# A change to a kernel

A Trainium2 kernel in raw Bass. Each change is traced through the code before it is run; then its result is given, and at the end why.

## The inputs

From the reference program:

~~~python
kernel_name = 'mk_vit_tower_cls_d2_tok_img512_r4_6244b1'
~~~

The reference program's inputs, by name, type and shape:

~~~text
x: float32 [32, 3, 64, 64]
cls_tok: float32 [1, 1, 128]
L0_tok_W: float32 [128, 768]
L0_tok_b: float32 [128]
L0_attn_wq: complex64 [8, 16, 16]
L0_attn_wk: complex64 [8, 16, 16]
L0_attn_wv: complex64 [8, 16, 16]
L0_attn_w1: complex64 [128, 128]
L0_attn_w2: complex64 [128, 128]
L0_attn_gn_scale: float32 [128]
L0_attn_gn_bias: float32 [128]
L0_ffn_gate_w: float32 [8, 128]
L0_ffn_gate_b: float32 [8]
L0_ffn_sw1: float32 [2, 512, 128]
L0_ffn_sb1: float32 [2, 512]
L0_ffn_sw2: float32 [2, 128, 512]
L0_ffn_sb2: float32 [2, 128]
L0_ffn_rw1: float32 [8, 512, 128]
L0_ffn_rb1: float32 [8, 512]
L0_ffn_rw2: float32 [8, 128, 512]
L0_ffn_rb2: float32 [8, 128]
L1_attn_w_qkv: float32 [128, 1536]
L1_attn_b_qkv: float32 [1536]
L1_attn_th1: float32 [8, 8]
L1_attn_th2: float32 [8, 8]
L1_attn_w_out: float32 [512, 128]
L1_attn_b_out: float32 [128]
L1_ffn_Wg: float32 [128, 32]
L1_ffn_W1: float32 [32, 128, 128]
L1_ffn_b1: float32 [32, 128]
L1_ffn_W2: float32 [32, 128, 128]
L1_ffn_b2: float32 [32, 128]
~~~

## The kernel

This version passes the check below. Parts that the changes do not touch are left out, as marked.

~~~python
from contextlib import ExitStack
import numpy as np
import concourse.bass as bass
from concourse import mybir
F32 = mybir.dt.float32
I32 = mybir.dt.int32
U32 = mybir.dt.uint32
F32R = mybir.dt.float32r
BF16 = mybir.dt.bfloat16
ALU = mybir.AluOpType
ACT = mybir.ActivationFunctionType
AX = mybir.AxisListType
B, S, D = 32, 17, 128
T = B * S
IMGS = 7
GT = IMGS * S
G = -(-T // GT)
KC = 6
H, E16 = 8, 16
EA, FF, FC = 10, 512, 4
NS = 2
ER = EA - NS
BS = 128
NB = (2 * T + ER * (BS - 1)) // BS
QUADS = NB // 4
REGION = 1024
REGION_BITS = 10
ROOMS = 64 * BS
RW = D + 4
SPARE = 16 * BS
RING = 3
WRING = 8
NX = 8
STEPS = 4
# ... lines 35 to 42 left out
HALF = T // 2
GRPS = 8
PER = B // GRPS
Q = 32
TP = T + Q - S
BATCH = 2
BATCHES = GRPS // BATCH
A_BANKS = (2, 3, 6, 7)
DOTS_BANK = (0, 1, 0, 1)
OUT_BANK = (0, 3, 0, 3, 0)
FOLD_BANK = (0, 3)
EM = 32
CAP = int(np.ceil(1.25 * 2 * T / EM))
PAIRS = EM // 2
ROOM = 64
TAKEN = 48
WHOLE = 112
WHOLE_LAST = 64
STRIDE = 1024
PIECES = ((0, 2), (2, 8), (8, PAIRS))
# ... lines 63 to 68 stand in the diff
VG_BANKS = (5, 6, 7, 5, 6)
EPS = 1e-5
def rows(g):
    return min(GT, T - g * GT)
def cols(g):
    return slice(g * GT, g * GT + rows(g))
def build(nc, dram, out):
    with ExitStack() as ctx:
        def sb(name, shape, dt=F32):
            return ctx.enter_context(nc.sbuf_tensor(name, shape, dt))
        def sb_in(scope, name, shape, dt=F32):
            return scope.enter_context(nc.sbuf_tensor(name, shape, dt))
        def sem(name):
            return ctx.enter_context(nc.semaphore(name))
        ps = ctx.enter_context(nc.psum_tensor("ps", [128, 8, 512], F32))
        ident = sb("ident", [128, 128])
        gate_w = sb("gate_w", [128, ER])
        gate_b = sb("gate_b", [1, ER])
        iota = sb("iota", [GT, EM])
        route_c = sb("route_c", [GT, STEPS + ER * ER + NX])
# ... lines 89 to 92 left out
        sb2_all = sb("sb2_all", [GT, NS, D])
        pair_ids = sb("pair_ids", [GT, 2 * G], I32)
        spare_row = sb("spare_row", [128, NB], U32)
# ... lines 96 to 99 left out
        b1_cols = sb("b1_cols", [128, NS * FC])
# ... lines 101 to 111 left out
        before = sb("before", [GT, GT], BF16)
# ... lines 113 to 141 left out
        place_of = sb("place_of", [GT, 2, EM])
        slot_rank = sb("slot_rank", [GT, G, 2])
        first_slot = sb("first_slot", [GT, G, 2])
        own_slot = sb("own_slot", [GT, G, 2])
        slot = sb("slot", [GT, G, 2], U32)
        gap = sb("gap", [GT, G, 2])
        gap_sum = sb("gap_sum", [GT, G])
        pair_w2 = sb("pair_w2", [GT, G, 2])
        carried = sb("carried", [GT, G])
# ... lines 151 to 156 stand in the diff
        with ExitStack() as experts0:
            w1_s = sb_in(experts0, "w1_s", [128, NS, FF])
            w2_s = sb_in(experts0, "w2_s", [128, NS, FC, D])
            w_ring = sb_in(experts0, "w_ring", [128, WRING, WIDE])
        m1 = sb("m1", [128, EM, D])
        m2 = sb("m2", [128, EM, D])
        o2_tok = sb("o2_tok", [GT, G, 2, D])
        ymoe = sb("ymoe", [GT, G, D])
        moe_b2 = sb("moe_b2", [128, PAIRS, D])
        xb2 = sb("xb2", [128, PAIRS, RW])
        with ExitStack() as retention:
# ... lines 168 to 173 left out
            w_ret_out = sb_in(retention, "w_ret_out", [128, D])
# ... lines 175 to 179 left out
            centre_w = sb_in(retention, "centre_w", [128, D // 2])
# ... lines 181 to 204 left out
            m_x = sb_in(hidden0, "m_x", [128, H, D])
            w_f = sb_in(hidden0, "w_f", [128, H, D])
        with ExitStack() as attention1:
            keysT = sb_in(attention1, "keysT", [128, H, T])
            heldT = sb_in(attention1, "heldT", [128, H, T])
            xq = sb_in(attention1, "xq", [128, GRPS, D])
            sm_e = sb_in(attention1, "sm_e", [128, GRPS, H, S])
            probsT = sb_in(attention1, "probsT", [128, GRPS, H, Q])
# ... lines 213 to 223 stand in the diff
        loaded, landed = {}, {}
        for names in together:
            shared_sem = sem("ld_" + names[0])
            for n in names:
                loaded[n], landed[n] = shared_sem, 16 * len(names)
        for n in small:
            if n not in loaded:
                loaded[n], landed[n] = sem("ld_" + n), 16
# ... lines 232 to 236 left out
        dve_step = sem("dve_step")
# ... lines 238 to 327 left out
        gap_ready = sem("gap_ready")
        gap_exp = sem("gap_exp")
        scattered2 = sem("scattered2")
        x2_loaded = [sem(f"x2_loaded{p}") for p in range(len(PIECES))]
        x2_turned = sem("x2_turned")
        x2T_ready = sem("x2T_ready")
        up2_done = sem("up2_done")
        hid2_ready = sem("hid2_ready")
        down2_done = sem("down2_done")
# ... lines 337 to 342 stand in the diff
        result_ready = sem("result_ready")
        stored = sem("stored")
        rooms = nc.dram_tensor("rooms", (ROOMS, RW), F32).ap()
        rooms2 = nc.dram_tensor("rooms2", (EM * STRIDE, RW), F32).ap()
        x_rows = nc.dram_tensor("x_rows", (TP, D), F32).ap()
        o_rows = nc.dram_tensor("o_rows", (SPARE + 2 * T, D), F32).ap()
        thresholds = route_c[:, 0:STEPS]
        below = route_c[:, STEPS:STEPS + ER * ER].rearrange("p (a b) -> p a b", a=ER)
        block_step = route_c[:, STEPS + ER * ER:]
# ... lines 352 to 354 left out
        def pair_rows():
            return o_rows[SPARE:, :].rearrange("(t k) d -> t (k d)", k=2)
# ... lines 357 to 369 left out
        def here(eng, *names):
            for n in names:
                eng.wait_ge(loaded[n], landed[n])
# ... lines 373 to 375 left out
        def _(sp):
            def load(name, dst, src):
                sp.dma_start(dst, src).then_inc(loaded[name], 16)
            for c in range(KC):
                sp.dma_start(patchesT[:, c, :], dram["patchesT"][:, c, :]).then_inc(patches_loaded[c], 16)
            load("ident", ident[:], dram["ident"])
            load("w_proj", w_proj[:], dram["w_proj"])
            load("w_vg", w_vg[:], dram["w_vg"])
            load("decay", decay[:], dram["decay"])
            load("centre_w", centre_w[:], dram["centre_w"])
            load("w_ret_out", w_ret_out[:], dram["w_ret_out"])
            for name, tile in (("gate_w", gate_w), ("gate_b", gate_b), ("iota", iota), ("route_c", route_c),
                               ("b1_cols", b1_cols),
                               ("pair_ids", pair_ids), ("spare_row", spare_row)):
                load(name, tile[:], dram[name])
            load("sb2_all", sb2_all[:].rearrange("p e d -> p (e d)"), dram["sb2_all"].partition_broadcast(GT))
            sp.dma_start(w1_s[:], dram["w1_s"]).then_inc(shared_loaded, 16)
            sp.wait_ge(zeroed, 1)
            for at, n in [(e * REGION, 5) for e in range(ER)] + [((ER - 1) * REGION + 5 * BS, 3)]:
                sp.dma_start(rooms[at:at + n * BS, :].rearrange("(p r) d -> p (r d)", p=BS),
                             zeros[:, 0:n * RW]).then_inc(rooms_zero, 16)
            sp.dma_start(w2_s[:], dram["w2_s"]).then_inc(shared_loaded, 16)
            load("b2_all", b2_all[:].rearrange("p e d -> p (e d)"), dram["b2_all"].partition_broadcast(128))
            load("w_t", w_t[:], dram["w_t"])
            load("w_out", w_out[:], dram["w_out"])
            load("th1_q", th1_q[:], dram["th1_q"])
            load("th2_v", th2_v[:], dram["th2_v"])
            load("b_out", b_out[:], dram["b_out"].partition_broadcast(GT))
            load("router_w", router_w[:], dram["router_w"])
            load("moe_b1", moe_b1[:], dram["moe_b1"])
            sp.dma_start(rooms2.rearrange("(e r) d -> e r d", e=EM)[:, 0:TAKEN, :].rearrange("e r d -> e (r d)").rearrange(
                "e (a c) -> e a c", a=12), zeros[0:EM, 0:TAKEN * RW // 12].unsqueeze(1).to_broadcast([EM, 12, TAKEN * RW // 12])
                         ).then_inc(rooms2_zero, 16)
            sp.dma_start(x_rows[T:TP, :], zeros[0:TP - T, 0:D]).then_inc(x_stored, 16)
            for b in range(ER):
                sp.dma_start(w_ring[:, b, :], dram["w_routed"][:, b, :]).then_inc(w_landed[b], 16)
            sp.wait_ge(scattered, 16 * 2 * G)
            for b in range(ER):
                sp.dma_start(xb[:, b, :], rooms[b * REGION:b * REGION + BS, :]).then_inc(xb_loaded[b], 16)
            sp.wait_ge(tables_ready, 2)
            for b in range(ER, NB):
                at = sp.value_load(room_at[0:1, b - ER:b - ER + 1], min_val=0, max_val=ROOMS - BS)
                own = nc.s_assert_within(at >> REGION_BITS, 0, ER - 1,
                                         skip_runtime_bounds_check_because="rows start below ER * REGION")
                sp.wait_ge(block_down, b - WRING + 1)
                sp.dma_start(xb[:, b, :], rooms[bass.ds(at, BS), :]).then_inc(xb_loaded[b - ER], 16)
                sp.dma_start(w_ring[:, b % WRING, :], dram["w_routed"][:, bass.ds(own, 1), :].rearrange(
                    "p a f -> p (a f)")).then_inc(w_landed[b % WRING], 16)
            sp.wait_ge(o_scattered, 16 * NB)
            for g in range(G):
                load_main(sp, o_tok, o_loaded[g], g)
            for g in range(G):
                sp.wait_ge(xn_ready, 2 * G + g + 1)
                sp.dma_start(x_rows[g * GT:g * GT + rows(g), :], xn[0:rows(g), g, :]).then_inc(x_stored, 16)
# ... lines 430 to 435 stand in the diff
                sp.dma_start(moe_b2[ROOM * half:ROOM * half + ROOM].rearrange("p j d -> p (j d)"),
                             dram["moe_b2"][half].partition_broadcast(ROOM)).then_inc(moe_b2_loaded, 16)
            expert_rows = rooms2.rearrange("(j two r) d -> two r j d", two=2, r=STRIDE)
            sp.wait_ge(xb2_zero, 1)
            sp.wait_ge(scattered2, 16 * 2 * G)
            for p, (first, past_) in enumerate(PIECES):
# ... lines 442 to 448 stand in the diff
            for g in (0, 2):
                sp.wait_ge(result_ready, g + 1)
                sp.dma_start(out[g * GT:g * GT + rows(g), :], ymoe[0:rows(g), g, :]).then_inc(stored, 16)
            sp.wait_ge(result_ready, G)
            sp.dma_start(out[LAST * GT:LAST * GT + WHOLE_LAST, :], ymoe[0:WHOLE_LAST, LAST, :]).then_inc(stored, 16)
            sp.wait_ge(stored, 16 * (G + 1))
        @blk.gpsimd
        def _(pool):
            def load(name, dst, src):
                pool.dma_start(dst, src).then_inc(loaded[name], 16)
# ... lines 459 to 472 left out
            load("embed_rows", embed_rows[:], dram["embed_rows"])
            load("embed_ind", embed_ind[:], dram["embed_ind"])
            load("parity", parity[:], dram["parity"])
# ... lines 476 to 482 left out
            load("gn_scale", gn_scale[:], dram["gn_scale"].partition_broadcast(GT))
            load("gn_bias", gn_bias[:], dram["gn_bias"].partition_broadcast(GT))
            load("before", before[:], dram["before"])
            load("ones", ones[:], dram["ones"])
            load("room_base", room_base[:], dram["room_base"])
            pool.wait_ge(zeroed, 1)
            rstd(0)
            def gates(g):
                n = rows(g)
                pool.wait_ge(silu_ready, g + 1)
                nc.gpsimd.tensor_tensor(gate_s[0:n, g, :], gate[0:n, g, :], gn_scale[0:n, :],
                                        ALU.mult).then_inc(gates_ready, 1)
                nc.gpsimd.tensor_tensor(gate_o[0:n, g, :], gate[0:n, g, :], gn_bias[0:n, :],
                                        ALU.mult).then_inc(gates_ready, 1)
# ... lines 497 to 513 left out
            here(pool, "gn_scale", "gn_bias")
# ... lines 515 to 517 left out
            here(pool, "pair_ids")
            nc.gpsimd.tensor_copy(xm[:, :, :, D:D + 1].bitcast(I32).rearrange("p g k a -> p (g k) a"),
                                  pair_ids[:].unsqueeze(2)).then_inc(ids_ready, 1)
# ... lines 521 to 536 left out
                        rooms2[:], bass.IndirectOffsetOnAxis(ap=slot[0:n, g, k:k + 1], axis=0),
                        xm[0:n, g, k, :], None).then_inc(scattered2, 16)
            def spread_rows2(j):
                past_ = ROOM + TAKEN
                pool.wait_ge(o2_ready, j + 1)
                nc.gpsimd.indirect_dma_start(
                    o_rows[:], bass.IndirectOffsetOnAxis(ap=result_row2[0:past_, j:j + 1], axis=0),
                    o2_sb[0:past_, j, :], None).then_inc(o2_scattered, 16)
            pool.wait_ge(rooms2_zero, 16)
# ... lines 546 to 552 stand in the diff
            def turn_out(layer, groups=range(G)):
                for g in groups:
                    act.wait_ge(xn_turned, layer * G + g + 1)
                    nc.scalar.copy(xT[:, cols(g)], ps[:, TURN_BANK[layer] + g % 2, 0:rows(g)]).then_inc(xT_ready, 1)
            for c in range(KC):
                act.dma_start(patch_w[:, c, :], dram["patch_w"][:, c, :]).then_inc(patches_loaded[c], 16)
            act.wait_ge(embed_done, 1)
            nc.scalar.copy(embed_tile[:], ps[0:GT, 5, 0:D]).then_inc(rows_out, 1)
            here(act, "w_proj")
# ... lines 562 to 586 left out
            def head_root(g):
                n = rows(g)
                act.wait_ge(gn_inv_ready, g + 1)
                own = slice(g * H, (g + 1) * H)
                nc.scalar.activation(gn_rstd[0:n, own], gn_inv[0:n, own], ACT.Sqrt).then_inc(grstd_ready, 1)
# ... lines 592 to 639 left out
            def first_hidden(u, ups):
                act.wait_ge(up_done, ups)
                at = 256 * (u % 2)
                nc.scalar.activation(hid_s[:, u // FC, u % FC, 0:FRONT], ps[:, FIRST_BANK[u], at:at + FRONT],
                                     ACT.Gelu, bias=b1_cols[:, u:u + 1]).then_inc(hid_ready, 1)
            def rest_hidden(u, ups):
                act.wait_ge(up_done, ups)
                nc.scalar.activation(hid_s[:, u // FC, u % FC, FRONT:T], ps[:, u % 4, 0:T - FRONT],
                                     ACT.Gelu, bias=b1_cols[:, u:u + 1]).then_inc(hid_ready, 1)
# ... lines 649 to 685 left out
            def exponents(b):
                act.wait_ge(dots_read, b + 1)
                own = sm_e[:, BATCH * b:BATCH * b + BATCH]
                nc.scalar.activation(own, own, ACT.Exp).then_inc(sme_ready, 1)
# ... lines 690 to 747 left out
            nc.scalar.activation(gap[:], gap[:], ACT.Exp).then_inc(gap_exp, 1)
            here(act, "moe_b1")
            def rectified(j):
                act.wait_ge(up2_done, j + 1)
                for half in range(2):
                    e = 2 * j + half
                    at = 2 * ROOM * half + ROOM * half
                    nc.scalar.activation(hid2[:, e, :], ps[:, 2 + j % 2, at:at + ROOM],
# ... lines 756 to 762 stand in the diff
            for g in (1, 3):
                act.wait_ge(result_ready, g + 1)
                act.dma_start(out[g * GT:g * GT + rows(g), :], ymoe[0:rows(g), g, :]).then_inc(stored, 16)
            act.wait_ge(result_ready, G)
            act.dma_start(out[LAST * GT + WHOLE_LAST:T, :], ymoe[WHOLE_LAST:rows(LAST), LAST, :]).then_inc(stored, 16)
        @blk.vector
        def _(dve):
            steps = [0]
            def step(ins):
                steps[0] += 1
                ins.then_inc(dve_step, 1)
                dve.wait_ge(dve_step, steps[0])
# ... lines 775 to 780 left out
            def variance(nth, g):
                dve.wait_ge(aggr_ready, nth * G + g + 1)
                nc.vector.tensor_scalar(ln_var[:, g:g + 1], mv[:, g, 1:2], EPS, None,
                                        ALU.add).then_inc(var_ready, 1)
            def normalise(nth, g):
                width = D if nth == 0 else D - 1
                dve.wait_ge(rstd_ready, g + 1 if nth == 0 else 2 * G - BY_ROOT + g + 1)
                nc.vector.tensor_scalar(xn[:, g, 0:width], h[:, g, 0:width], mv[:, g, 0:1], ln_rstd[:, g:g + 1],
                                        ALU.subtract, ALU.mult).then_inc(xn_ready, 1)
# ... lines 790 to 798 left out
            def embedded(g):
                dve.wait_ge(embed_done, g + 2)
                dve.wait_ge(rows_out, 1)
                return nc.vector.tensor_tensor(h[0:rows(g), g, :], ps[0:rows(g), g, 0:D], embed_tile[0:rows(g), :], ALU.add)
            layernorm(0, embedded)
            here(dve, "decay", "parity")
            dve.wait_ge(xT_ready, G)
            for s_ in range(2):
                nc.vector.tensor_scalar(kT[:, s_, :], xT[:, 0:T], parity[:, s_:s_ + 1], None, ALU.mult).then_inc(x_masked, 1)
            dve.wait_ge(proj_done, 2)
            nc.vector.tensor_copy(halves(qT0[:, 1, :]), ps[:, 2:4, 0:HALF]).then_inc(q_out, 1)
            def decayed(g):
# ... lines 811 to 813 left out
                for r in range(4):
                    dve.wait_ge(s_done, 4 * g + r + 1)
                    src = ps[0:n, r, 0:4 * GT].rearrange("p (j a n) -> p j a n", j=2, a=2)[:, :, :, 0:n]
                    nc.vector.tensor_tensor(sd[0:n, g % 2, r, :, :, 0:n], src,
                                            decay[0:n, r, :, 0:n].unsqueeze(2).to_broadcast([n, 2, 2, n]),
                                            ALU.mult).then_inc(s_out, 1)
            def heads(ap):
                return ap.rearrange("p (h e) -> p h e", h=H)
            def head_var(g):
                n = rows(g)
                own = slice(g * H, (g + 1) * H)
                dve.wait_ge(sq_ready, g + 1)
                nc.vector.tensor_reduce(gn_var[0:n, own], sq[0:n, g % 2], AX.X, ALU.add).then_inc(gvar_ready, 1)
                dve.wait_ge(gates_ready, 2 * g + 2)
                nc.vector.tensor_tensor(z[0:n, g, :], ps[0:n, 5, 0:D], gate_s[0:n, g, :],
                                        ALU.mult).then_inc(yc_gated, 1)
                dve.wait_ge(gvar_ready, g + 1)
                nc.vector.reciprocal(gn_inv[0:n, own], gn_var[0:n, own]).then_inc(gn_inv_ready, 1)
            def scale_heads(g):
# ... lines 833 to 835 left out
                nc.vector.tensor_tensor(heads(z[0:n, g, :]), heads(z[0:n, g, :]),
                                        gn_rstd[0:n, g * H:(g + 1) * H].unsqueeze(2).to_broadcast([n, H, E16]),
                                        ALU.mult).then_inc(z_scaled, 1)
            def retained(g):
                n = rows(g)
                dve.wait_ge(ret_done, g + 1)
                nc.vector.tensor_tensor(h[0:n, g, :], ps[0:n, 7, 0:D], h[0:n, g, :], ALU.add).then_inc(h_joined, 1)
# ... lines 843 to 845 left out
            def normalised(g, nth=1):
# ... lines 847 to 850 left out
                nc.vector.tensor_scalar(xm[0:n, g, 0, 0:D], h[0:n, g, :], mv[0:n, g, 0:1], ln_rstd[0:n, g:g + 1],
                                        ALU.subtract, ALU.mult).then_inc(xn_ready, 1)
            def pick(g):
                n = rows(g)
                dve.wait_ge(logits_done, g + 1)
                own = ps[0:n, 2 + g % 2, 0:ER]
                step(nc.vector.max(top8[0:n, g, :], own))
                nc.vector.max_index(top_i[0:n, g, :], top8[0:n, g, :], own).then_inc(picks_ready, 1)
            def mark(g, count):
                n = rows(g)
                own = slice(g, g + count)
                shape = [n, count, 2, ER]
                dve.wait_ge(picks_ready, g + count)
                nc.vector.tensor_tensor(first2[0:n, own], iota[0:n, 0:ER].unsqueeze(1).unsqueeze(1).to_broadcast(shape),
                                        top_i[0:n, own, 0:2].unsqueeze(3).to_broadcast(shape),
                                        ALU.is_equal).then_inc(pick_marked, count)
                dve.wait_ge(pick_marked, g + count)
                nc.vector.tensor_tensor(either[0:n, own], first2[0:n, own, 0, :], first2[0:n, own, 1, :],
                                        ALU.add).then_inc(first2_ready, count)
            def place(g, count):
# ... lines 871 to 875 left out
                with nc.allow_low_precision(reason="whole numbers below 2**24"):
                    nc.vector.tensor_reduce(room[0:n, g:g + count, :].rearrange("p g k -> p (g k)"), room_of[0:n, 0:2 * count],
                                            AX.X, ALU.add).then_inc(room_ready, count)
# ... lines 879 to 945 left out
            with nc.allow_low_precision(reason="whole numbers below 2**24"):
                nc.vector.tensor_reduce(block_of[:], past[:], AX.X, ALU.add).then_inc(tables_ready, 1)
            step(nc.vector.tensor_tensor(room_sum[:], room_sum[:], block_step[0:1], ALU.add))
            nc.vector.tensor_scalar(room_at[:], room_sum[:], float(ROOMS - BS), None, ALU.min).then_inc(tables_ready, 1)
            nc.vector.tensor_tensor(top_e[:], top8[:], top8[:, :, 0:1].to_broadcast([GT, G, 8]),
                                    ALU.subtract).then_inc(top_shifted, 1)
# ... lines 952 to 955 left out
            def shared_joined(g):
                n = rows(g)
                dve.wait_ge(shared_done, g + 1)
                nc.vector.tensor_tensor(h[0:n, g, :], ps[0:n, SHARED_BANKS[g], 0:D], h[0:n, g, :],
                                        ALU.add).then_inc(shared_added, 1)
            def block_biased(b):
                if b < ER:
                    bias = b2_all[:, b, :]
                else:
                    own = dve.value_load(block_of[0:1, b - ER:b - ER + 1], min_val=0, max_val=ER - 1)
                    bias = b2_all[:, bass.ds(own, 1), :].rearrange("p a d -> p (a d)")
                dve.wait_ge(block_down, b + 1)
                nc.vector.tensor_tensor(o_sb[:, b, :], ps[:, 4 + b % 2, 0:D], bias, ALU.add).then_inc(block_out, 1)
            here(dve, "w_t", "th1_q", "th2_v", "w_out")
            nc.vector.tensor_tensor(w_t[:, :, 0:D - 1], w_t[:, :, 0:D - 1], w_t[:, :, D - 1:D].to_broadcast([128, 12, D - 1]),
                                    ALU.subtract).then_inc(w_centred, 1)
# ... lines 972 to 983 left out
            def score_weights(c):
                nc.vector.tensor_tensor(q_mixed[:, c], w_t[:, c, 0:D].unsqueeze(1).to_broadcast([128, H, D]),
                                        th1_q[:, c, :].unsqueeze(2).to_broadcast([128, H, D]),
                                        ALU.mult).then_inc(q_mixed_ready, 1)
            def out_weights(c):
                nc.vector.tensor_tensor(out_mixed[:, c], w_out[:, c, :].unsqueeze(1).to_broadcast([128, H, D]),
                                        th2_v[:, c, :].unsqueeze(2).to_broadcast([128, H, D]),
                                        ALU.mult).then_inc(out_mixed_ready, 1)
# ... lines 992 to 1004 left out
            def experts_joined(g):
# ... lines 1006 to 1009 left out
                nc.vector.scalar_tensor_tensor(h[0:n, g, :], o_tok[0:n, g, 0, :], pair_w[0:n, g, 0:1], h[0:n, g, :],
                                               ALU.mult, ALU.add).then_inc(first_added, 1)
            def pair_joined(g):
                n = rows(g)
                dve.wait_ge(first_added, g + 1)
                nc.vector.scalar_tensor_tensor(h[0:n, g, :], o_tok[0:n, g, 1, :], pair_w[0:n, g, 1:2],
                                               h[0:n, g, :], ALU.mult, ALU.add).then_inc(h_joined, 1)
# ... lines 1017 to 1033 left out
            def shifted(b):
                own = slice(BATCH * b, BATCH * b + BATCH)
# ... lines 1036 to 1039 left out
                nc.vector.tensor_tensor(sm_e[:, own], dots, sm_max[:, own].unsqueeze(3).to_broadcast(shape),
                                        ALU.subtract).then_inc(dots_read, 1)
            def softmaxed(b):
                own = slice(BATCH * b, BATCH * b + BATCH)
# ... lines 1044 to 1047 left out
                nc.vector.tensor_tensor(probs[:, own, :, 0:S], sm_e[:, own], sm_sum[:, own].unsqueeze(3).to_broadcast(shape),
                                        ALU.mult).then_inc(probs_ready, 1)
                dve.wait_ge(probs_ready, b + 1)
                nc.vector.transpose(probsT[:, own].rearrange("p s h q -> p (s h q)"),
                                    probs[:, own].rearrange("p s h q -> p (s h q)")).then_inc(probsT_ready, 1)
            def attended(g):
                n = rows(g)
                dve.wait_ge(proj1_done, g + 1)
                nc.vector.tensor_tensor(h[0:n, g, :], ps[0:n, OUT_BANK[g], 0:D], h[0:n, g, :],
                                        ALU.add).then_inc(h_joined, 1)
                stats(3, g)
            def normalised3(g):
# ... lines 1060 to 1062 left out
                else:
                    dve.wait_ge(std_ready, BY_ROOT + g - BY_POW + 1)
                    step(nc.vector.reciprocal(ln_rstd[:, g:g + 1], ln_std[:, g:g + 1]))
                nc.vector.tensor_scalar(xm[0:n, g, 0, 0:D], h[0:n, g, :], mv[0:n, g, 0:1], ln_rstd[0:n, g:g + 1],
                                        ALU.subtract, ALU.mult).then_inc(xn_ready, 1)
            def pick2(g):
                n = rows(g)
                dve.wait_ge(logits_done, G + g + 1)
                own = ps[0:n, ROUTER_BANK[g], GT:GT + EM]
                step(nc.vector.max(top8[0:n, g, :], own))
                nc.vector.max_index(top_i[0:n, g, :], top8[0:n, g, :], own).then_inc(picks_ready, 1)
            def mark2(g):
# ... lines 1075 to 1077 left out
                nc.vector.tensor_tensor(marks2[0:n, g], iota[0:n].unsqueeze(1).to_broadcast(shape),
                                        top_i[0:n, g, 0:2].unsqueeze(2).to_broadcast(shape),
                                        ALU.is_equal).then_inc(pick_marked, 1)
            def place2(g):
                n = rows(g)
                dve.wait_ge(rank2_done, g + 1)
                step(nc.vector.tensor_tensor(place_of[0:n], marks2[0:n, g],
                                             ps[0:n, ROUTER_BANK[g], GT + EM:GT + 2 * EM].unsqueeze(1).to_broadcast([n, 2, EM]),
                                             ALU.mult))
                with nc.allow_low_precision(reason="whole numbers below 2**24"):
                    nc.vector.tensor_reduce(slot[0:n, g, :], place_of[0:n], AX.X, ALU.add).then_inc(slot_ready, 1)
# ... lines 1089 to 1129 left out
            nc.vector.tensor_scalar(own_slot[:], slot[:], 1.0, None, ALU.mult)
            step(nc.vector.tensor_scalar(first_slot[:], top_i[:, :, 0:2], float(STRIDE), None, ALU.mult))
            step(nc.vector.tensor_tensor(slot_rank[:], own_slot[:], first_slot[:], ALU.subtract))
            nc.vector.tensor_tensor(gap[:], top8[:, :, 0:2], top8[:, :, 0:1].to_broadcast([GT, G, 2]),
                                    ALU.subtract).then_inc(gap_ready, 1)
            dve.wait_ge(gap_exp, 1)
            pair_shape = [GT, G, 2]
            step(nc.vector.tensor_reduce(gap_sum[:], gap[:], AX.X, ALU.add))
            step(nc.vector.reciprocal(gap_sum[:], gap_sum[:]))
            step(nc.vector.tensor_tensor(pair_w2[:], gap[:], gap_sum[:].unsqueeze(2).to_broadcast(pair_shape), ALU.mult))
            step(nc.vector.scalar_tensor_tensor(pair_w2[:], slot_rank[:], float(CAP), pair_w2[:], ALU.is_lt, ALU.mult))
# ... lines 1141 to 1147 stand in the diff
                                                      h[0:n, g, :], ALU.mult, ALU.add)
            step(last)
            dve.wait_ge(moe_b2_loaded, 32)
            def slots_in(j):
# ... lines 1152 to 1165 stand in the diff
            slots_in(2)
            for j in range(1, PAIRS):
# ... lines 1168 to 1178 stand in the diff
                n = rows(g)
# ... lines 1180 to 1186 stand in the diff
            def mm(out_, lhsT, rhs, first=True, last=True):
                return nc.tensor.matmul(out_, lhsT, rhs, start=first, stop=last)
            def turn(ready, base, src, turned, evacuated, after=False, bank=5, banks=2, groups=range(G), between=None,
                     fill_bank=None):
                for g in groups:
                    n = rows(g)
                    pe.wait_ge(ready, base[g])
                    if g >= banks or after:
# ... lines 1195 to 1204 left out
            def fill(count, bank):
                for _ in range(count):
                    mm(ps[:, bank, :], filler[:, 0:128], filler[:])
            pe.wait_ge(filler_ready, 1)
            fill(6, 7)
            for c in range(KC):
                if c == KC // 2:
                    here(pe, "embed_ind", "embed_rows")
                    mm(ps[0:GT, 5, 0:D], embed_ind[:], embed_rows[:]).then_inc(embed_done, 1)
                pe.wait_ge(patches_loaded[c], 32)
                for g in range(G):
                    last = mm(ps[0:rows(g), g, 0:D], patchesT[:, c, cols(g)], patch_w[:, c, :], c == 0, c == KC - 1)
                    if c == KC - 1:
                        last.then_inc(embed_done, 1)
            here(pe, "w_proj")
            mm(ps[:, 7, 0:128], w_proj[:, 2, :], w_proj[:, 0, :], True, False)
            pe.wait_ge(proj_negated, 1)
            mm(ps[:, 7, 0:128], w_neg[:], w_proj[:, 1, :], False, True).then_inc(score_done, 1)
            mm(ps[:, 7, 128:256], w_proj[:, 2, :], w_proj[:, 1, :], True, False)
            mm(ps[:, 7, 128:256], w_proj[:, 3, :], w_proj[:, 0, :], False, True).then_inc(score_done, 1)
            fill(3, 6)
            here(pe, "ident")
# ... lines 1227 to 1229 left out
            for u in range(2):
                for a in range(2):
                    last = mm(ps[:, 2 * u + a, 0:HALF], w_score[:, u, :], xT[:, a * HALF:(a + 1) * HALF])
                last.then_inc(proj_done, 1)
            here(pe, "w_vg")
            def values_gates(g):
                if g >= 3:
                    pe.wait_ge(silu_ready, g - 2)
                mm(ps[0:rows(g), VG_BANKS[g], 0:3 * D], xT[:, cols(g)], w_vg[:]).then_inc(vg_done, 1)
            def scores(g):
                n = rows(g)
                for r in range(4):
                    own = slice(32 * r, 32 * r + 32)
                    if g >= 1:
                        pe.wait_ge(s_out, 4 * (g - 1) + r + 1)
                    for j in range(2):
                        dst = ps[0:n, r, 0:4 * GT].rearrange("p (j a n) -> p j a n", j=2, a=2)[:, j, :, 0:n]
                        last = mm(dst, kT[own, j, cols(g)], qT0[own, :, cols(g)])
                    last.then_inc(s_done, 1)
            def retain(g):
# ... lines 1250 to 1254 left out
                for j in range(2):
                    for a in range(2):
                        for r in range(4):
                            at = a * D + (2 * r + j) * E16
                            last = mm(ps[32 * r:32 * r + 32, 4, j * GT:j * GT + n],
                                      vg[0:n, g, at:at + 32], sd[0:n, g % 2, r, j, a, 0:n], a == 0, a == 1)
                last.then_inc(y_done, 1)
            def centre(g):
                n = rows(g)
                pe.wait_ge(yT_out, g + 1)
                if g == 0:
                    here(pe, "centre_w")
# ... lines 1267 to 1269 left out
                for j in range(2):
                    last = mm(ps[0:n, 5, 0:D].rearrange("p (r j e) -> p j r e", j=2, e=E16)[:, j], yT_raw[:, g % 2, j, 0:n], centre_w[:])
                last.then_inc(yc_done, 1)
            def turn_z(g):
# ... lines 1274 to 1281 left out
                mm(ps[0:D, 6, 0:n], z[0:n, g, :], ident[0:n, 0:n], False, True).then_inc(z_turned, 1)
# ... lines 1283 to 1290 left out
            def retention_out(g):
# ... lines 1292 to 1297 left out
                mm(ps[0:n, 7, 0:D], zT[:, cols(g)], w_ret_out[:]).then_inc(ret_done, 1)
            def first_logits(g):
# ... lines 1300 to 1304 left out
                mm(dst, xT[:, cols(g)], gate_w[:], False, True).then_inc(logits_done, 1)
            def rooms_of(g, count):
# ... lines 1307 to 1311 left out
                for own in range(g, g + count):
# ... lines 1313 to 1316 left out
                    last = mm(dst, before[0:n, 0:n], either[0:n, own, :], False, True)
                last.then_inc(room_done, count)
            def counts():
                pe.wait_ge(hid_ready, 6)
                for f in range(G):
                    n = rows(f)
                    last = mm(ps[0:GT, 5, 0:ER], ones[0:n, :], either[0:n, f, :], f == 0, f == G - 1)
                last.then_inc(counts_done, 1)
# ... lines 1325 to 1348 left out
            def shared_down(g):
# ... lines 1350 to 1358 left out
                for e in range(NS):
                    for c in range(FC):
                        last = mm(dst, hid_s[:, e, c, cols(g)], w2_s[:, e, c, :], e == 0 and c == 0,
                                  e == NS - 1 and c == FC - 1)
                last.then_inc(shared_done, 1)
# ... lines 1364 to 1438 left out
            def block_ups(b):
# ... lines 1440 to 1443 left out
                for c in range(FC):
                    last = mm(ps[:, b % 2, c * BS:(c + 1) * BS],
                              w_ring[:, b % WRING, c * 128:(c + 1) * 128],
                              xbT[:, b, :])
                last.then_inc(block_up, 1)
            def block_downs(b):
# ... lines 1450 to 1454 left out
                for c in range(FC):
                    last = mm(ps[:, 4 + b % 2, 0:D], hid_b[:, b % RING, c, :],
                              w_ring[:, b % WRING, FF + FC + c * D:FF + FC + (c + 1) * D], c == 0, c == FC - 1)
                last.then_inc(block_down, 1)
# ... lines 1459 to 1469 left out
            def mixed(half):
                if half == 0:
                    pe.wait_ge(q_mixed_ready, 4)
                for c in range(4):
                    last = mm(ps[:, half, :], w_t[:, 4 + c, 0:D],
                              q_mixed[:, c, 4 * half:4 * half + 4, :].rearrange("p g d -> p (g d)"), c == 0, c == 3)
                last.then_inc(m_done, 1)
            def folded(half, steps=range(4)):
# ... lines 1478 to 1480 left out
                for c in steps:
                    last = mm(ps[:, FOLD_BANK[half], :], w_t[:, 8 + c, 0:D],
                              out_mixed[:, c, 4 * half:4 * half + 4, :].rearrange("p g d -> p (g d)"), c == 0, c == 3)
                if 3 in steps:
                    last.then_inc(wf_done, 1)
# ... lines 1486 to 1496 left out
            def dots(b):
                if b >= 2:
                    pe.wait_ge(dots_read, b - 1)
                for s_ in range(BATCH):
                    for i in range(PER):
                        at = S * (PER * (BATCH * b + s_) + i)
                        last = mm(ps[Q * i:Q * i + Q, DOTS_BANK[b], s_ * H * S:(s_ + 1) * H * S].rearrange(
                            "p (h m) -> p h m", h=H), xT[:, at:at + Q], keysT[:, :, at:at + S])
                last.then_inc(dots_done, 1)
            def held(b):
# ... lines 1507 to 1509 left out
                for s_ in range(BATCH):
                    grp = BATCH * b + s_
                    for i in range(PER):
                        last = mm(ps[:, 4 + i, s_ * H * S:(s_ + 1) * H * S].rearrange("p (h q) -> p h q", h=H),
                                  xq[Q * i:Q * i + Q, grp, :], probsT[Q * i:Q * i + Q, grp, :, 0:S])
                last.then_inc(held_done, 1)
            def project(g, heads=range(H)):
# ... lines 1517 to 1520 left out
                for hh in heads:
                    last = mm(ps[0:n, OUT_BANK[g], 0:D], heldT[:, hh, cols(g)], w_f[:, hh, :], hh == 0, hh == H - 1)
                if H - 1 in heads:
                    last.then_inc(proj1_done, 1)
# ... lines 1525 to 1530 left out
            def router_logits(g):
# ... lines 1532 to 1534 left out
                mm(ps[0:rows(g), ROUTER_BANK[g], GT:GT + EM], xT[:, cols(g)], router_w[:]).then_inc(logits_done, 1)
            def slot_ranks(g):
# ... lines 1537 to 1544 left out
                for k in range(2):
                    last = mm(dst, before[0:n, 0:n], marks2[0:n, g, k, :], False, k == 1)
                last.then_inc(rank2_done, 1)
# ... lines 1548 to 1606 left out
            here(pe, "m1", "m2")
            pe.wait_ge(h_joined, 4 * G)
            fill(FILLS, 6)
            def pair_turned(j):
                for p, (first, past_) in enumerate(PIECES):
                    if j == first:
# ... lines 1613 to 1616 left out
            def pair_up(j):
# ... lines 1618 to 1620 left out
                for half in range(2):
                    last = mm(ps[:, 2 + j % 2, 2 * ROOM * half:2 * ROOM * (half + 1)], m1[:, 2 * j + half, :], x2T[:, j, :])
                last.then_inc(up2_done, 1)
            def pair_down(j):
                pe.wait_ge(hid2_ready, 2 * (j + 1))
                if j >= 2:
                    pe.wait_ge(o2_ready, j - 1)
                for half in range(2):
                    last = mm(ps[ROOM * half:ROOM * (half + 1), 4 + j % 2, 0:D], hid2[:, 2 * j + half, :], m2[:, 2 * j + half, :])
                last.then_inc(down2_done, 1)
# ... lines 1631 to 1633 left out
            pair_up(1)
            pair_down(0)
            pair_turned(2)
            pair_turned(3)
            pair_down(1)
            pair_up(2)
            for j in range(2, PAIRS):
                if j + 2 < PAIRS:
                    pair_turned(j + 2)
# ... lines 1643 to 1648 stand in the diff
    x = i["x"].reshape(B, 3, 4, 16, 4, 16).transpose(1, 3, 5, 0, 2, 4).reshape(3 * 256, B, 16)
    xp = np.zeros((3 * 256, B, S), f)
    xp[:, :, 1:] = x
    a["patchesT"] = xp.reshape(KC, 128, T).transpose(1, 0, 2)
    a["patch_w"] = i["L0_tok_W"].T.reshape(KC, 128, D).transpose(1, 0, 2)
    a["embed_rows"] = np.stack([i["L0_tok_b"], i["cls_tok"].reshape(D)])
    is_cls = (np.arange(GT) % S == 0)
    a["embed_ind"] = np.stack([~is_cls, is_cls]).astype(f)
    a["ident"] = np.eye(128, dtype=f)
    def parts(w):
        return w.view(f).reshape(*w.shape, 2)
    wq, wk, wv = (parts(i["L0_attn_" + n]) for n in ("wq", "wk", "wv"))
    proj = np.zeros((128, 2, 2, H, E16), f)
    vgw = np.zeros((128, 3, H, E16), f)
# ... lines 1663 to 1668 left out
    vgw[:, 2] = parts(i["L0_attn_w1"])[:, :, 0].reshape(128, H, E16)
    a["w_proj"] = proj.reshape(128, 4, 128)
    a["w_vg"] = vgw.reshape(128, 3 * D)
    a["w_ret_out"] = parts(i["L0_attn_w2"])[:, :, 0]
    odd = np.arange(128) // E16 % 2
    a["parity"] = np.stack([odd == 0, odd == 1], axis=1).astype(f)
    a["gn_scale"], a["gn_bias"] = i["L0_attn_gn_scale"], i["L0_attn_gn_bias"]
    gammas = (1.0 - np.exp(np.linspace(np.log(1.0 / 512.0), np.log(1.0 / 32.0), H))).astype(f)
    at = np.arange(GT)
    same = at[:, None] // S == at[None, :] // S
    late = at[None, :] - at[:, None]
    dec = [np.where(same & (late >= 0), g.astype(np.float64) ** np.maximum(late, 0), 0.0) for g in gammas]
    a["decay"] = np.stack(dec).astype(f).reshape(4, 2, GT, GT).transpose(2, 0, 1, 3)
    centre = np.zeros((4, 2, E16, 4, E16), f)
    for r in range(4):
        centre[r, 0, :, r] = np.eye(E16, dtype=f) - f(1.0 / E16)
    a["centre_w"] = centre.reshape(128, D // 2)
    a["gate_w"] = i["L0_ffn_gate_w"].T
    a["gate_b"] = i["L0_ffn_gate_b"][None]
    less = np.arange(ER)[None, :] < np.arange(ER)[:, None]
    a["route_c"] = np.broadcast_to(np.concatenate(
        [BS * np.arange(1, STEPS + 1), less.reshape(-1), BS * np.arange(1, NX + 1)]).astype(f), (GT, STEPS + ER * ER + NX))
    a["room_base"] = np.concatenate([REGION * np.arange(ER), STRIDE * np.arange(EM)]).astype(f)[None]
    a["pair_ids"] = np.ascontiguousarray(
# ... lines 1693 to 1698 stand in the diff
    a["b1_cols"] = i["L0_ffn_sb1"].reshape(NS * FC, 128).T
    a["w_routed"] = np.concatenate(
        [i["L0_ffn_rw1"].transpose(2, 0, 1), i["L0_ffn_rb1"].reshape(ER, FC, 128).transpose(2, 0, 1),
         i["L0_ffn_rw2"].reshape(ER, D, FC, 128).transpose(3, 0, 2, 1).reshape(128, ER, FC * D)], axis=2)
    a["b2_all"] = i["L0_ffn_rb2"].reshape(ER * D)
    a["sb2_all"] = i["L0_ffn_sb2"].reshape(-1)
    w_all = np.concatenate([i["L1_attn_w_qkv"], i["L1_attn_b_qkv"][None]], axis=0)
    a["w_t"] = w_all.T.reshape(12, 128, D + 1).transpose(1, 0, 2)
    own_head = 2 * np.arange(4)[None, :] + np.arange(128)[:, None] // DH
    a["th1_q"] = i["L1_attn_th1"].T[own_head]
    a["th2_v"] = i["L1_attn_th2"][own_head]
    a["w_out"] = i["L1_attn_w_out"].reshape(4, 128, D).transpose(1, 0, 2)
    a["b_out"] = i["L1_attn_b_out"]
    a["router_w"] = i["L1_ffn_Wg"]
    a["before"] = (at[:, None] < at[None, :]).astype(f)
    a["ones"] = np.ones((GT, GT), f)
    a["m1"] = i["L1_ffn_W1"].transpose(1, 0, 2)
    a["m2"] = i["L1_ffn_W2"].transpose(1, 0, 2)
    a["moe_b1"] = i["L1_ffn_b1"].T
    a["moe_b2"] = i["L1_ffn_b2"].reshape(PAIRS, 2, D).transpose(1, 0, 2).reshape(2, PAIRS * D)
    return {k: np.ascontiguousarray(v) for k, v in a.items()}
def kernel(**inputs):
    import concourse.bacc as bacc
    from concourse.bass_utils import run_bass_kernel_spmd
    arrays = lay_out({k: np.ascontiguousarray(v) for k, v in inputs.items()})
    nc = bacc.Bacc("TRN2", target_bir_lowering=False, num_devices=1)
    dram = {k: nc.dram_tensor("in_" + k, v.shape, mybir.dt.from_np(v.dtype), kind="ExternalInput").ap()
            for k, v in arrays.items()}
    out = nc.dram_tensor("out_h", (T, D), F32, kind="ExternalOutput").ap()
    build(nc, dram, out)
    r = run_bass_kernel_spmd(nc, [{"in_" + k: v for k, v in arrays.items()}], core_ids=[0])
    return r.results[0]["out_h"].reshape(B, S, D)
~~~

## The check

Each version is built for the chip and then run in the instruction-level simulator with its race detector on. The run must end, and the outputs must be finite and agree with the reference within bounds. A version can fail by a data race, a semaphore race, a deadlock, NaN or inf, wrong values, a read of memory that it has not written, or a refusal by the build. The simulator fills memory that was never written with NaN and refuses most reads of bytes that still belong to an earlier tile. The race detector takes semaphore waits and drains, with what follows from them, as order. Queue order serves between TensorE's matmuls and transposes, except in the row-tile case below; on another engine it does not order a compute instruction's write after an earlier compute instruction's read, whatever the distance. It also counts as data races, when nothing orders them, two engines on one PSUM bank and 32-partition quadrant, reads included; two matmuls from different row tiles of one tiling mode into one bank and quadrant; and two Pool instructions in which different Q7 cores both read or both write the same 16 partitions, the cores being counted from each operand's start partition. A wait on an engine's compute instruction covers its earlier compute instructions. Most reads of SBUF or PSUM bytes last written under another tensor's name are refused, padding included.

## Change 1, to the kernel above

~~~diff
--- before.py
+++ after.py
@@ -63,6 +63,9 @@
 LAST = G - 1
 BY_POW = 2
 FILLS = 38
+OWN = 3
+SENT = PAIRS - OWN
+OWN_BANK = (6, 7, 0, 1, 2)
 ROUTER_BANK = (1, 2, 1, 2, 1)
 TURN_BANK = (5, 0, 4, 0)
 FILL_BANK = (0, None, None, None)
@@ -151,6 +154,10 @@
         fallback = sb("fallback", [GT, G])
         kept = sb("kept", [GT, G])
         result_row2 = sb("result_row2", [128, PAIRS], U32)
+        own_c = sb("own_c", [128, GT + 2 * G])
+        own_id = sb("own_id", [128, OWN])
+        own_at = sb("own_at", [128, 2 * G, OWN])
+        sent_w = sb("sent_w", [GT, G, 2])
         sm_max = sb("sm_max", [128, GRPS, H])
         sm_sum = sb("sm_sum", [128, GRPS, H])
         probs = sb("probs", [128, GRPS, H, Q])
@@ -213,11 +220,12 @@
         x2T = sb("x2T", [128, PAIRS, 2 * ROOM])
         hid2 = sb("hid2", [128, EM, ROOM])
         o2_sb = sb("o2_sb", [128, PAIRS, D])
+        own = sb("own", [128, 2 * G, OWN, GT])
         small = ["embed_ind", "embed_rows", "ident", "w_proj", "w_vg", "w_ret_out",
                  "gn_scale", "gn_bias", "parity", "decay", "centre_w", "gate_w", "gate_b", "iota", "b1_cols", "b2_all", "sb2_all", "route_c", "room_base", "pair_ids", "spare_row",
                  "w_t", "th1_q", "th2_v", "w_out", "b_out", "router_w", "before", "ones", "moe_b1",
-                 "m1", "m2"]
-        together = (("m1", "m2"), ("w_ret_out", "centre_w", "gate_w", "gate_b", "iota", "route_c", "b1_cols", "sb2_all", "pair_ids", "spare_row"),
+                 "m1", "m2", "own_c"]
+        together = (("m1", "m2", "own_c"), ("w_ret_out", "centre_w", "gate_w", "gate_b", "iota", "route_c", "b1_cols", "sb2_all", "pair_ids", "spare_row"),
                     ("b2_all", "w_t", "w_out", "th1_q", "th2_v", "b_out", "router_w", "moe_b1"),
                     ("before", "ones", "room_base"),
                     ("embed_rows", "embed_ind"), ("gn_scale", "gn_bias"))
@@ -337,6 +345,7 @@
         moe_b2_loaded = sem("moe_b2_loaded")
         xb2_zero = sem("xb2_zero")
         o2_ready = sem("o2_ready")
+        own_marked = sem("own_marked")
         o2_scattered = sem("o2_scattered")
         o2_loaded = [sem(f"o2_loaded{g}") for g in range(G)]
         first_paired = sem("first_paired")
@@ -430,6 +439,7 @@
             sp.wait_ge(x_stored, 16 * (G + 1))
             for i in range(PER):
                 sp.dma_start(xq[Q * i:Q * i + Q, :, :], image_rows(i)).then_inc(xq_loaded, 16)
+            load("own_c", own_c[:], dram["own_c"])
             load("m1", m1[:], dram["m1"])
             load("m2", m2[:], dram["m2"])
             for half in range(2):
@@ -442,7 +452,7 @@
                 for half in range(2):
                     sp.dma_start(xb2[ROOM * half:ROOM * half + TAKEN, first:past_, :],
                                  expert_rows[half, 0:TAKEN, first:past_, :]).then_inc(x2_loaded[p], 16)
-            sp.wait_ge(o2_scattered, 16 * PAIRS)
+            sp.wait_ge(o2_scattered, 16 * SENT)
             load_main(sp, o2_tok, o2_loaded[0], 0)
             load_main(sp, o2_tok, o2_loaded[2], 2)
             load_main(sp, o2_tok, o2_loaded[4], 4)
@@ -546,7 +556,7 @@
             rstd(3, range(0, BY_POW))
             for g in range(G):
                 scatter2(g)
-            for j in range(PAIRS):
+            for j in range(SENT):
                 spread_rows2(j)
         @blk.scalar
         def _(act):
@@ -756,7 +766,7 @@
                                          ACT.Relu, bias=moe_b1[:, e:e + 1]).then_inc(hid2_ready, 1)
             for j in range(PAIRS):
                 rectified(j)
-            act.wait_ge(o2_scattered, 16 * PAIRS)
+            act.wait_ge(o2_scattered, 16 * SENT)
             load_rest(act, o2_tok, o2_rest_loaded)
             load_main(act, o2_tok, o2_loaded[1], 1)
             load_main(act, o2_tok, o2_loaded[3], 3)
@@ -1141,7 +1151,8 @@
             step(nc.vector.tensor_reduce(carried[:], pair_w2[:], AX.X, ALU.add))
             nc.vector.tensor_scalar(fallback[:], carried[:], 1e-12, None, ALU.is_le)
             step(nc.vector.tensor_scalar(kept[:], carried[:], 1e-12, None, ALU.is_gt))
-            nc.vector.tensor_tensor(pair_w2[:], pair_w2[:], kept[:].unsqueeze(2).to_broadcast(pair_shape), ALU.mult)
+            step(nc.vector.tensor_tensor(pair_w2[:], pair_w2[:], kept[:].unsqueeze(2).to_broadcast(pair_shape), ALU.mult))
+            nc.vector.scalar_tensor_tensor(sent_w[:], first_slot[:], float(2 * SENT * STRIDE), pair_w2[:], ALU.is_lt, ALU.mult)
             for g in range(G):
                 n = rows(g)
                 last = nc.vector.scalar_tensor_tensor(h[0:n, g, :], xm[0:n, g, 0, 0:D], fallback[0:n, g:g + 1],
@@ -1152,14 +1163,28 @@
                 for p, (first, past_) in enumerate(PIECES):
                     if j == first:
                         dve.wait_ge(x2_loaded[p], 32)
-                        nc.vector.tensor_tensor(
+                        step(nc.vector.tensor_tensor(
                             result_row2[:, first:past_], xb2[:, first:past_, D:D + 1].bitcast(U32).rearrange("p b a -> p (b a)"),
-                            spare_row[:, first:past_], ALU.max)
+                            spare_row[:, first:past_], ALU.max))
                 dve.wait_ge(x2_turned, j + 1)
                 nc.vector.tensor_copy(x2T[:, j, :], ps[:, j % 2, 0:2 * ROOM]).then_inc(x2T_ready, 1)
             def pair_biased(j):
                 dve.wait_ge(down2_done, j + 1)
                 nc.vector.tensor_tensor(o2_sb[:, j, :], ps[:, 4 + j % 2, 0:D], moe_b2[:, j, :], ALU.add).then_inc(o2_ready, 1)
+            def own_tokens():
+                step(nc.vector.tensor_scalar(own_id[:], result_row2[:, SENT:PAIRS], 1.0, None, ALU.mult))
+                step(nc.vector.tensor_tensor(own_at[:], own_id[:].unsqueeze(1).to_broadcast([128, 2 * G, OWN]),
+                                             own_c[:, GT:GT + 2 * G].unsqueeze(2).to_broadcast([128, 2 * G, OWN]), ALU.subtract))
+            def own_mark(gk):
+                nc.vector.tensor_tensor(own[:, gk], own_c[:, 0:GT].unsqueeze(1).to_broadcast([128, OWN, GT]),
+                                        own_at[:, gk].unsqueeze(2).to_broadcast([128, OWN, GT]), ALU.is_equal).then_inc(own_marked, 1)
+            def own_added(g):
+                n = rows(g)
+                dve.wait_ge(down2_done, PAIRS + g + 1)
+                for k in range(2):
+                    at_ = D * k
+                    step(nc.vector.scalar_tensor_tensor(h[0:n, g, :], ps[0:n, OWN_BANK[g], at_:at_ + D], pair_w2[0:n, g, k:k + 1],
+                                                        h[0:n, g, :], ALU.mult, ALU.add))
             slots_in(0)
             slots_in(1)
             pair_biased(0)
@@ -1168,11 +1193,19 @@
                 if j + 2 < PAIRS:
                     slots_in(j + 2)
                 pair_biased(j)
+                if j == 6:
+                    here(dve, "own_c")
+                    own_tokens()
+                if 6 < j < PAIRS:
+                    own_mark(j - 7)
+            own_mark(2 * G - 1)
+            for g in range(G):
+                own_added(g)
             def first_pair(g):
                 n = rows(g)
                 dve.wait_ge(o2_loaded[g], 16)
                 dve.wait_ge(o2_rest_loaded, 32)
-                nc.vector.scalar_tensor_tensor(h[0:n, g, :], o2_tok[0:n, g, 0, :], pair_w2[0:n, g, 0:1], h[0:n, g, :],
+                nc.vector.scalar_tensor_tensor(h[0:n, g, :], o2_tok[0:n, g, 0, :], sent_w[0:n, g, 0:1], h[0:n, g, :],
                                                ALU.mult, ALU.add).then_inc(first_paired, 1)
             first_pair(0)
             for g in range(G):
@@ -1180,7 +1213,7 @@
                 if g + 1 < G:
                     first_pair(g + 1)
                 dve.wait_ge(first_paired, g + 1)
-                nc.vector.scalar_tensor_tensor(ymoe[0:n, g, :], o2_tok[0:n, g, 1, :], pair_w2[0:n, g, 1:2], h[0:n, g, :],
+                nc.vector.scalar_tensor_tensor(ymoe[0:n, g, :], o2_tok[0:n, g, 1, :], sent_w[0:n, g, 1:2], h[0:n, g, :],
                                                ALU.mult, ALU.add).then_inc(result_ready, 1)
         @blk.tensor
         def _(pe):
@@ -1643,6 +1676,17 @@
                 if j + 1 < PAIRS:
                     pair_up(j + 1)
                 pair_down(j)
+            def own_sum(g):
+                n = rows(g)
+                pe.wait_ge(own_marked, 2 * (g + 1))
+                for k in range(2):
+                    at_ = D * k
+                    for o in range(OWN):
+                        last = mm(ps[0:n, OWN_BANK[g], at_:at_ + D], own[:, 2 * g + k, o, 0:n], o2_sb[:, SENT + o, :], o == 0, o == OWN - 1)
+                last.then_inc(down2_done, 1)
+            pe.wait_ge(o2_ready, PAIRS)
+            for g in range(G):
+                own_sum(g)
 def lay_out(i):
     f = np.float32
     a = {}
@@ -1693,6 +1737,8 @@
         (SPARE + np.arange(2)[None, None, :] + 2 * (GT * np.arange(G)[None, :, None] + at[:, None, None])).astype(np.int32).reshape(
             GT, 2 * G))
     a["spare_row"] = (np.arange(128)[:, None] + BS * np.arange(NB)[None]).astype(np.uint32)
+    starts = SPARE + np.arange(2)[None, :] + 2 * GT * np.arange(G)[:, None]
+    a["own_c"] = np.broadcast_to(np.concatenate([2 * np.arange(GT), starts.reshape(-1)]).astype(f), (128, GT + 2 * G))
     a["iota"] = np.broadcast_to(np.arange(EM, dtype=f), (GT, EM))
     a["w1_s"] = i["L0_ffn_sw1"].transpose(2, 0, 1)
     a["w2_s"] = i["L0_ffn_sw2"].reshape(NS, D, FC, 128).transpose(3, 0, 2, 1)
~~~

### Trace

1. The diff, hunk by hunk.
- Constants: OWN=3, SENT=13, OWN_BANK=(6,7,0,1,2).
- New SBUF: own_c [128,129], own_id [128,3], own_at [128,10,3], sent_w [119,5,2], and own [128,10,3,119] after o2_sb.
- own_c joins the m1/m2 load semaphore; a new semaphore own_marked; SP loads own_c.
- Scatters fall from 16 to 13, and both o2_scattered waits with them.
- DVE: the pair_w2 multiply becomes a step; sent_w is new; the result_row2 max becomes a step; own_tokens, own_mark, own_added are new; the final two multiplies use sent_w.
- PE: own_sum writes five banks and increments down2_done. lay_out adds own_c.

2. Constants: T=544, GT=119, G=5, last group 544-476=68 rows, SPARE=2048, PAIRS=16, CAP=ceil(42.5)=43, TAKEN=48.

3. Shared load semaphore. `landed[n] = shared_sem, 16 * len(names)` now gives 48. SP issues three loads, 3*16=48. PE `here(pe, "m1", "m2")` and DVE `here(dve, "own_c")` both wait for 48, the full total, so no partial sum can satisfy them. own_c is in `small`, and lay_out supplies it as fp32 of shape (128, 119+10). Closed.

4. Does the membership test pick the right tokens? An id is 2048+k'+2t. starts[2g+k] = 2048+k+238g. own_at = 2(t-119g)+(k'-k). It is compared with 2m for m 0..118. For k'≠k the difference is odd, so no match; for k'=k the match is m=t-119g when that is in 0..118. First: g=0,k=0,t=0 gives 0. Middle: t=250,g=2 gives 24, m=12. Last: t=543,g=4 gives 134, m=67, inside n=68. Empty rows have id 0, raised by `spare_row` to at most 127+15*128=2047, which is below every start, so own_at is negative. All values are exact in fp32.

5. Weights. sent_w = (first_slot < 26*1024)*pair_w2. first_slot is expert*1024, so experts 0..25 go by DRAM and 26..31 (pairs 13..15) by own_sum. Slots with rank at or above 43 have pair_w2 zero on both paths. A token with no row in pairs 13..15 gets a zero sum. No contribution is counted twice or lost.

6. Could the omitted scatters leave NaN to be multiplied by zero? o2_tok reads o_rows, which layer 0 filled for its token pairs: o_tok was loaded from there after `o_scattered, 16 * NB`. Those are finite layer-0 expert results; 0 times finite is 0. Closed.

7. Is result_row2[:, 13:16] ready for own_tokens at j==6? In iteration 6, `slots_in(j + 2)` is slots_in(8), and 8 is the first index of piece (8,16). Its max is now inside step(), so it has completed before pair_biased(6) and own_tokens. own_id is stepped, own_at is stepped, and the first own_mark comes at j=7. A uint32 input multiplied by 1.0 into fp32 is an ordinary conversion. Shapes: [128,1,3] and [128,10,1] broadcast to [128,10,3]; own_mark has [128,3,119] three times. Legal for VectorE.

8. Marks: j=7..15 give gk 0..8, then own_mark(9). PE waits for 2,4,6,8,10. DVE then waits for down2_done 17..21. PE enters own_sum after `o2_ready, PAIRS`, supplied by pair_biased(15), whose own wait is down2_done 16, issued before own_sum. There is no cycle. down2_done and o2_ready are each raised by one engine in order, so the longer count gives no ambiguity.

9. PSUM. Groups 0 and 1 use banks 6 and 7, whose last use in this phase is the PE fill into 6; attention's readers of both fed heldT and the joined h that PE waited for by `h_joined, 4 * G`. Banks 0 and 1 were read by DVE in slots_in, before the DVE instruction that made o2_ready 16. Bank 2 was read by ACT in rectified(14); pair_down(15) waits hid2_ready 32, covering it. While DVE reads bank OWN_BANK[g], PE writes a different bank. Banks 4 and 5 are not touched.

10. Two groups in one bank: k=0 columns 0:128 finish with o==2, then k=1 starts at 128:256. The Trainium skill's PSUM page says the first matmul clears the bank's bits, not the data; the k=0 sum needs no further accumulation, so it survives. Operands are fp32, K=128, M=119 or 68, N=128. All are full row tiles.

11. Are all 128 rows of o2_sb[:, 13..15] written and finite? pair_down writes partitions 0..63 and 64..127, pair_biased writes all 128 with moe_b2 covering both halves. Rows 48..63 and 112..127 carry xb2 padding; the line that zeroes it is left out, but pair_up already uses every one of the 128 x2T columns, and `sp.wait_ge(xb2_zero, 1)` orders it. A NaN there would need unfilled padding, which the full-width result_row2 reads would have met already. The exact extent of the memset is not printed.

12. own memory. x2T, hid2, o2_sb occupy 24576 bytes, own 14280, so 38856 from the base, below attention1's 17408*2+4096+4352+8192=51456 from that base. It can reuse heldT and xq bytes. DVE waited proj1_done for every group in attended, after PE read heldT, and the xq reads precede that through heldT. Every own[:, gk] column is written before PE reads it. Persistent growth is about 700 bytes; the total cannot be formed.

13. DVE neighbours. sent_w reads pair_w2 after its new step and is covered by `step(last)`. own_added reads one PSUM tensor, h and a pointer scalar, each in a step, so k=1 and first_pair see the finished h. pair_w2 was stepped too.

14. Name shadowing: nested functions assign their own `own` locally; own_mark and own_sum do not assign it. Printed lines at block level in DVE and PE do not assign it either. Unprinted ones are not guessed at.

15. Forecast: no fault follows from the printed lines. The riskiest new access is PE writing bank 2 behind ScalarE's rectified reads, closed by `pe.wait_ge(hid2_ready, 2 * (j + 1))`; next is own over freed heldT, closed by the proj1_done waits. Remaining doubt lies in space and unprinted lines. A pass is expected.

Verdict before the run: it passes the check (chance of passing: 84 in 100).

### Result

The version passed the check.

## Why change 1 passed

A near version failed with a data race:

~~~text
PsumBankConflict: PSUM bank conflict (core 0): DVE READ(ps) and the earlier PE WRITE(ps) both use PSUM bank 6, partitions 0-31, and nothing orders them: the earlier instruction is PE instruction #785 and engine DVE is only synchronized with PE instructions through #775.
Prior Instruction I-3161 :  PE Matmult out=[dt.float32@ps_set+3456:[[4096, 119], [1, 128]]] in=[dt.float32@o2_sb_set+1664:[[2048, 128], [1, 128]], dt.float32@own_set+1785:[[3570, 128], [1, 119]]] start_tensor_calc=True stop_tensor_calc=False tile_size=(128, 128) tile_position=(0, 0) 
[cut]
~~~

From that version to this one:

~~~diff
--- before.py
+++ after.py
@@ -66,6 +66,5 @@
 OWN = 3
 SENT = PAIRS - OWN
-OWN_BANK = (6, 7, 6, 7, 0)
-OWN_COL = (0, 0, 256, 256, 256)
+OWN_BANK = (6, 7, 0, 1, 2)
 ROUTER_BANK = (1, 2, 1, 2, 1)
 TURN_BANK = (5, 0, 4, 0)
@@ -1184,5 +1183,5 @@
                 dve.wait_ge(down2_done, PAIRS + g + 1)
                 for k in range(2):
-                    at_ = OWN_COL[g] + D * k
+                    at_ = D * k
                     step(nc.vector.scalar_tensor_tensor(h[0:n, g, :], ps[0:n, OWN_BANK[g], at_:at_ + D], pair_w2[0:n, g, k:k + 1],
                                                         h[0:n, g, :], ALU.mult, ALU.add))
@@ -1682,5 +1681,5 @@
                 pe.wait_ge(own_marked, 2 * (g + 1))
                 for k in range(2):
-                    at_ = OWN_COL[g] + D * k
+                    at_ = D * k
                     for o in range(OWN):
                         last = mm(ps[0:n, OWN_BANK[g], at_:at_ + D], own[:, 2 * g + k, o, 0:n], o2_sb[:, SENT + o, :], o == 0, o == OWN - 1)
~~~

Five groups' sums are built by TensorE while VectorE adds earlier ones. `own_added(g)` waits only for `down2_done, PAIRS + g + 1`. `own_sum(g)` waits only for `own_marked, 2 * (g + 1)`, so nothing holds TensorE behind VectorE's reads. Correctness rests on `OWN_BANK = (6, 7, 0, 1, 2)`: no bank is used twice.

The near version had `(6, 7, 6, 7, 0)`, with `OWN_COL` moving later groups to column 256. Its message fits: output offset 3456 is 6*512 + 384, so bank 6, column 256 + 128. `own_set+1785` is 5*357, so gk = 5: group 2, k = 1, first o. Six matmuls per group put #775 at the end of group 0 and #785 ten later. The VectorE read is therefore likely in `own_added(0)`. Disjoint columns did not help.

The rule is in the message and in the Trainium skill's PSUM page: two engines on one bank and quadrant need an order, whatever the columns. The skill reports hardware errors and wrong data for such pairs; the near version's chip behaviour is not run.

The reused banks 0, 1 and 2 are freed first by `pe.wait_ge(o2_ready, PAIRS)` and by `pair_down`'s wait on `hid2_ready`.

The trace in hindsight. Step 9 decided it: "While DVE reads bank OWN_BANK[g], PE writes a different bank." The five entries are distinct, so this holds. Step 15 ranked bank 2 behind ScalarE as riskiest; that access is closed by the `hid2_ready` wait, while the near run points at bank reuse between groups.



Step 11 rested on the left-out zeroing of `xb2` and partly on a guess that NaN would have shown earlier. Step 9 leaned on unprinted readers of banks 6 and 7, step 12 on an unformed space total, and step 14 on unprinted block-level names. In the check the result settles all four doubts: no NaN, race, space refusal or shadowed name appeared.

To carry over. When a change adds matmul groups that another engine drains in a pipeline, list the PSUM bank of each group and check that any bank and quadrant written again has an order between TensorE's later write and the earlier group's reader, such as a wait by TensorE on that reader; separate columns of one bank do not replace that order.
